# A change to a kernel

A Trainium2 kernel in raw Bass. Each change is traced through the code before it is run; then its result is given, and at the end why.

## The inputs

From the reference program:

~~~python
kernel_name = 'mk_hybrid_d1_jaxref_r8_91c56b'
~~~

The reference program's inputs, by name, type and shape:

~~~text
L0_attn_a_x: float32 [16, 256, 128]
L0_attn_a_W_attn: float32 [128, 384]
L0_attn_a_W_proj: float32 [128, 128]
L0_attn_b_W_in: float32 [128, 512]
L0_attn_b_conv_w: float32 [4, 1, 256]
L0_attn_b_conv_b: float32 [256]
L0_attn_b_W_x: float32 [256, 96]
L0_attn_b_W_dt: float32 [64, 256]
L0_attn_b_b_dt: float32 [256]
L0_attn_b_A_log: float32 [256, 16]
L0_attn_b_D: float32 [256]
L0_attn_b_W_out: float32 [256, 128]
L0_ffn_w_freq_real: float32 [128, 128]
L0_ffn_w_freq_imag: float32 [128, 128]
L0_ffn_bias: float32 [128]
~~~

## The kernel

This version passes the check below. Parts that the changes do not touch are left out, as marked.

~~~python
from contextlib import ExitStack
import numpy as np
import concourse.bass as bass
from concourse import mybir
F32 = mybir.dt.float32
BF16 = mybir.dt.bfloat16
ALU = mybir.AluOpType
ACT = mybir.ActivationFunctionType
AX = mybir.AxisListType
P = 128
B, T, C = 16, 256, 128
TT = T // P
NH, HS, NL = 16, 8, 64
NP = NH // 2
POOLED = T // NL
NITER = 6
ZC = NL + HS
VC = HS + 1
DI, DT = 256, 2
# ... lines 20 to 28 stand in the diff
LN_MOST = 2.0 ** 62
TAB = {}
_at = 0
for _name, _n in (("ident", P), ("halfsum", P), ("cos", P), ("sin", P), ("nsin", P), ("icos", P),
                  ("insin", P), ("headmask", NH), ("part1", 1), ("part2", 1), ("eps", 1), ("one", 1)):
    TAB[_name] = (_at, _at + _n)
    _at += _n
TABW = _at
def shape_tables():
    tab = np.zeros((P, TABW), np.float32)
    p = np.arange(P)
    angle = 2 * np.pi * (np.outer(p, p) % C) / C
    def put(name, a):
        tab[:, TAB[name][0]:TAB[name][1]] = a
# ... lines 43 to 58 left out
class Link:
    def __init__(self, sem, per_batch):
        self.sem, self.per_batch = sem, per_batch
    def start(self, b):
        self.base, self.n = b * self.per_batch, 0
    def __call__(self, eng, ins):
        self.n += 1
        ins.then_inc(self.sem, 1)
        eng.wait_ge(self.sem, self.base + self.n)
def hybrid_layer_kernel(nc, x, W_attn, W_proj, W_in, conv_w, conv_b, W_x, W_dt, b_dt, A_log, D, W_out,
                        w_re, w_im, bias, tab, pick, out):
    ctx = ExitStack()
    with ctx:
# ... lines 72 to 99 left out
        xin = sb("xin", [P, TT, C])
        a_xn = sb("a_xn", [P, TT, C])
# ... lines 102 to 168 left out
        PS = ctx.enter_context(nc.psum_tensor("PS", [P, 8, 512], F32))
        names = """weights_in tables_in x_in xres_in x_out
            pick_cast expA negA_ready convw_ready wx3_ready filled zeros_ready fT_ps fT_sb ffnM_ps ffnM_sb
            a_xn_ready a_xT_ps a_xT_ready v_ps v_ready qk_ps qk_ready qz_ready kz_ready lm_ready
            K_ps K_sub K_exp K_ready N_ps N_max N_exp NT_ps NT_act NT_dve nv_ps w_ready
            cs_ps Y0_ps YZ_ready L_ps L_sub L_exp LT_ps LT_act LT_dve
            heads_go sq_ps A_ready M_ready H_ready cube_ps zp_ready
            y_ps y_ready yT_ps yT_ready proj_ps x1_ready x1b_ready f_xn_ready f_xT_ps f_xT_ready f_ps x2_ready
            m_xn_ready m_xT_ps m_xT_ready conv_ps conv_out res_ps res_out gate_exp gate_cut gate_ready u_ready
            dlr_ps dlr_ready bc_ps bc_hi bc_ready dt_ps abs_read max_ready sp_ready delta_ready du_ready uD_ready sres_ready x2b_ready
            b_ps c_ps c_ready dA_ready dBu_ready h_ready hc_ready hs_ready y_acc ym_ready out_ps x3_ready x3b_ready
            g_xn_ready g_xT_ps g_xT_ready g_ps x4_ready""".split()
        S = {n: sem(n) for n in names}
        var_ready = [sem(f"var_ready{n}") for n in range(4)]
        rs0_ready = [sem(f"rs0_ready{n}") for n in range(4)]
        dve_link = [Link(sem(f"dve_link{n}"), k) for n, k in enumerate(DVE_LINKS)]
        act_link = [Link(sem(f"act_link{n}"), k) for n, k in enumerate(ACT_LINKS)]
        NW = 15
        block = ctx.enter_context(nc.Block())
        def pipeline(eng, *stages):
            def turn_of_loop(i, lowest, highest):
                for slot in range(SLOTS):
# ... lines 191 to 201 stand in the diff
        @block.sync
        def _(sp):
            def tokens(ap, b):
                return ap[bass.ds(b, 1), :, :].rearrange("b (t p) c -> p (b t) c", p=P)
            def load_x(b):
                sp.dma_start(xin[:, :, :], tokens(x, b)).then_inc(S["x_in"], 16)
            def load_residual(b):
                sp.dma_start(xres[:, :, :], tokens(x, b)).then_inc(S["xres_in"], 16)
            def store(b):
                sp.wait_ge(S["x4_ready"], b + 1)
                sp.dma_start(tokens(out, b), x4[:, :, :]).then_inc(S["x_out"], 16)
            sp.dma_start(tb[:, :], tab).then_inc(S["tables_in"], 16)
            load_x(0)
            sp.dma_start(wqkv[:, :], W_attn).then_inc(S["weights_in"], 16)
# ... lines 216 to 234 left out
            def turn_of_loop(i, with_store):
                if not isinstance(i, int) or i < B + 1:
                    if not isinstance(i, int) or i > 1:
                        sp.wait_ge(S["x1_ready"], i - 1)
                    if not isinstance(i, int) or i > 3:
                        sp.wait_ge(S["x_out"], 16 * (i - 3))
                    if not isinstance(i, int) or i > 0:
                        load_residual(i - 1)
                if not isinstance(i, int) or i < B - 1:
                    sp.wait_ge(S["a_xn_ready"], i + 1)
                    load_x(i + 1)
                if with_store:
                    store(i - 3)
            for i in range(4):
                turn_of_loop(i, i == 3)
            with sp.Fori(4, B - 1) as i:
                turn_of_loop(i, True)
            for i in range(B - 1, B + 3):
                turn_of_loop(i, True)
            sp.wait_ge(S["x_out"], 16 * B)
        @block.tensor
        def _(pe):
# ... lines 257 to 272 left out
            def turn(src, bank, done):
                for t in range(TT):
                    mm = pe.transpose(bank[:, t * P:(t + 1) * P], src[:, t, :], ident)
                mm.then_inc(done, 1)
            def project(xT, w, bank, done):
                for t in range(TT):
                    mm = pe.matmul(bank[:, t * C:(t + 1) * C], xT[:, t * P:(t + 1) * P], w,
                                   start=True, stop=True)
                mm.then_inc(done, 1)
            def by_head(bank, lhs, rhs, c0, done):
                order = [(s, 4 * s + p) for p in range(4) for s in range(2)]
                order += [(1 - s, 4 * s + p) for p in range(4) for s in range(2)]
                pe.sem_inc(S["heads_go"], 1)
                for s, q in order:
                    h = slice(s * NL, (s + 1) * NL)
                    mm = pe.matmul(pairs(bank)[h, q, c0:ZC], lhs[h, q, 0:NL], rhs[h, q, c0:ZC],
# ... lines 289 to 312 stand in the diff
                        pe.wait_ge(S["NT_act"], 2 * b + 1)
                        pe.wait_ge(S["NT_dve"], 2 * b + 1)
                    for p in range(4):
                        q = 8 * h + 2 * p
# ... lines 317 to 324 stand in the diff
                            mm = pe.transpose(PS[:, t, p * P:(p + 1) * P], EN[:, p, t * P:(t + 1) * P], ident)
                        mm.then_inc(S["NT_ps"], 1)
                if slot == 9:
                    pe.wait_ge(S["K_ready"], b + 1)
                    pe.wait_ge(S["NT_dve"], 2 * b + 2)
                    pe.matmul(PS[:, 1, :], const("halfsum"), Kw[:, :, 0:NL], start=True, stop=True
                              ).then_inc(S["cs_ps"], 1)
                    pe.wait_ge(S["NT_act"], 2 * b + 2)
                    for p in range(NP):
                        for t in range(TT):
                            mm = pe.matmul(PS[:, 0, p * 2 * VC:(p + 1) * 2 * VC], ENT[:, t, p, :],
                                           v1[:, t, 2 * p:2 * p + 2, :], start=(t == 0), stop=(t == TT - 1))
                    mm.then_inc(S["nv_ps"], 1)
# ... lines 338 to 345 stand in the diff
                    else:
                        pe.wait_ge(S["LT_act"], 2 * b + 1)
                        pe.wait_ge(S["LT_dve"], 2 * b + 1)
                    for t in range(TT):
# ... lines 350 to 357 stand in the diff
                            mm = pe.transpose(PS[:, t, p * P:(p + 1) * P],
                                              EL[:, t, 2 * p:2 * p + 2, :], ident)
                        mm.then_inc(S["LT_ps"], 1)
            def inverse(b, slot):
                j, cube = slot // 2, slot % 2
                if j < NITER and not cube:
                    pe.wait_ge(S["YZ_ready"], b * NITER + j + 1)
                    if j == 0 and (not isinstance(b, int) or b > 0):
                        pe.wait_ge(S["x2_ready"], b)
                    by_head(2, Yz, Yz, 0, S["sq_ps"])
                if j < NITER and cube:
                    pe.wait_ge(S["M_ready"], b * NITER + j + 1)
                    by_head(2, Az, Mr, NL if j == NITER - 1 else 0, S["cube_ps"])
                if slot == 12:
                    pe.wait_ge(S["zp_ready"], b + 1)
                    pe.wait_ge(S["LT_act"], 2 * b + 2)
                    pe.wait_ge(S["LT_dve"], 2 * b + 2)
                    for t in range(TT):
                        for p in range(NP):
                            at = (t * NP + p) * 2 * VC
                            mm = pe.matmul(PS[:, 2, at:at + 2 * VC], ELT[:, t, p, :], zp[:, p, :],
                                           start=True, stop=True)
                    mm.then_inc(S["y_ps"], 1)
                if slot == 13:
                    pe.wait_ge(S["y_ready"], b + 1)
                    turn(yat[:, :, :, :].rearrange("p t h d -> p t (h d)"), PS[:, 3, :], S["yT_ps"])
# ... lines 384 to 428 stand in the diff
                                       start=True, stop=True)
                    mm.then_inc(S["dt_ps"], 1)
            def sums(b, slot):
                k = NU - 1 if slot == 11 else UNIT_AT.get(slot, 0) - 1
                if k >= 0:
                    pe.wait_ge(S["hs_ready"], b * NU + k + 1)
                    pe.matmul(PS[:, 7, :], ident, hs[:, k % 2, :, :], start=(k == 0), stop=(k == NU - 1)
                              ).then_inc(S["y_acc"], 1)
            def scans(b, slot):
                if slot in UNIT_AT:
                    k = UNIT_AT[slot]
                    if k == 0:
                        pe.wait_ge(S["bc_ready"], b + 1)
                        if not isinstance(b, int) or b > 0:
# ... lines 443 to 462 left out
                if slot == 15:
                    pe.wait_ge(S["g_xn_ready"], b + 1)
                    turn(g_xn, PS[:, 6, :], S["g_xT_ps"])
# ... lines 466 to 468 left out
            pipeline(pe, (1, inverse), (3, scans), (0, softmaxes), (2, inner), (3, sums))
        @block.scalar
        def _(act):
# ... lines 472 to 474 left out
            def first_rstd(b, n):
                act.wait_ge(var_ready[n], b + 1)
                act_link[n](act, act.activation(rs[n][:, 0, :], mv[n][:, :, 1], ACT.Ln, bias=const("eps")))
                act.activation(rs[n][:, 1, :], rs[n][:, 0, :], ACT.Exp, scale=-0.5).then_inc(rs0_ready[n], 1)
            act.wait_ge(S["weights_in"], 16 * NW)
            act.wait_ge(S["tables_in"], 16)
            act.activation(negA[:, :, :], negA[:, :, :], ACT.Exp).then_inc(S["expA"], 1)
            act.wait_ge(S["expA"], 1)
            act.activation(negA[:, :, :], negA[:, :, :], ACT.Copy, scale=-1.0).then_inc(S["negA_ready"], 1)
            act.activation(pick_s[:, :, :], pick_f[:, :].rearrange("p (n m) -> p n m", m=P), ACT.Copy
                           ).then_inc(S["pick_cast"], 1)
            act.wait_ge(S["fT_ps"], 1)
            copy(fT[:, :, :], PS[:, 0, 0:2 * P].rearrange("p (a m) -> p a m", m=P)).then_inc(S["fT_sb"], 1)
            act.wait_ge(S["ffnM_ps"], 1)
# ... lines 489 to 525 stand in the diff
            def inverse(b, slot):
                j, cube = slot // 2, slot % 2
                if slot == 0:
                    act_link[1].start(b)
                if j < NITER and not cube:
                    act.wait_ge(S["sq_ps"], b * NITER + j + 1)
                    copy(Az[:, :, :], pairs(2)[:, :, 0:ZC]).then_inc(S["A_ready"], 1)
                if slot == 13:
                    act.wait_ge(S["yT_ps"], b + 1)
# ... lines 535 to 541 stand in the diff
                bank, link = PS[:, 4, :], act_link[2]
# ... lines 543 to 583 stand in the diff
                                   ).then_inc(S["sp_ready"], 1)
            def copy_c(b, slot):
                if slot == 0:
                    act_link[3].start(b)
                if slot in UNIT_AT:
                    k = UNIT_AT[slot]
                    if k >= 2:
                        act.wait_ge(S["hs_ready"], b * NU + k - 1)
                    act.wait_ge(S["c_ps"], b * NU + k + 1)
                    copy(c_sb[:, k % 2, :, :], PS[:, 6, :].rearrange("p (n t) -> p n t", t=T)
                         ).then_inc(S["c_ready"], 1)
                if slot == 0:
                    decay(b, 0)
                if slot == 13:
                    first_rstd(b, 3)
                if slot == 15:
                    act.wait_ge(S["g_xT_ps"], b + 1)
                    copy(g_xT[:, :], PS[:, 6, 0:T]).then_inc(S["g_xT_ready"], 1)
            def decay(b, k):
                if k == 0:
                    act.wait_ge(S["delta_ready"], b + 1)
                if k >= 2:
                    act.wait_ge(S["h_ready"], b * NU + k - 1)
                for d in range(DT):
                    for n in range(NQ):
                        ins = act.activation(dA[:, k % 2, d, n, 1:T], delta[:, d, 1:T], ACT.Exp,
                                             scale=negA[:, d, NQ * k + n:NQ * k + n + 1])
                ins.then_inc(S["dA_ready"], 1)
# ... lines 612 to 618 stand in the diff
            pool.memset(dA[:, :, :, :, :], 0.0)
            pool.memset(xpT[:, :], 0.0)
            pool.memset(v1[:, :, :, :], 1.0).then_inc(S["filled"], 1)
            pool.wait_ge(S["filled"], 1)
            pool.memset(zp[0:NL, :, HS], YS)
            pool.memset(zp[NL:P, :, VC + HS], YS).then_inc(S["zeros_ready"], 1)
            def biased(b, dst, src, ready, done):
                pool.wait_ge(ready, b + 1)
# ... lines 627 to 633 stand in the diff
                                       ).then_inc(S["kz_ready"], 1)
            def inverse(b, slot):
# ... lines 636 to 646 stand in the diff
                                       ).then_inc(S["delta_ready"], 1)
# ... lines 648 to 654 stand in the diff
                                       ).then_inc(S["sres_ready"], 1)
            def scans(b, slot):
                if slot in UNIT_AT:
                    k = UNIT_AT[slot]
                    pool.wait_ge(S["h_ready"], b * NU + k + 1)
                    pool.wait_ge(S["c_ready"], b * NU + k + 1)
                    pool.tensor_tensor(hc[:, :, :, :].rearrange("p d n t -> p d (n t)"),
                                       hst[:, k % 2, :, :, :].rearrange("p d n t -> p d (n t)"),
                                       c_sb[:, k % 2, :, :].rearrange("p n t -> p (n t)").unsqueeze(1)
                                       .broadcast_to([P, DT, NQ * T]), ALU.mult).then_inc(S["hc_ready"], 1)
                    pool.wait_ge(S["hc_ready"], b * NU + k + 1)
                    if k >= 2:
                        pool.wait_ge(S["y_acc"], b * NU + k - 1)
                    pool.tensor_tensor(hs[:, k % 2, :, :], hc[:, :, 0, :], hc[:, :, 1, :], ALU.add
# ... lines 669 to 674 left out
            pipeline(pool, (1, inverse), (3, scans), (2, inner), (0, softmaxes))
        @block.vector
        def _(dve):
# ... lines 678 to 687 left out
            def statistics(n, src):
                for t in range(TT):
                    ins = dve.bn_stats(st[n][:, t, :], src[:, t, :])
                dve_link[n](dve, ins)
                dve.memset(pause[:, :], 0.0)
                for t in range(TT):
                    ins = dve.bn_aggr(mv[n][:, t, :], st[n][:, t, :])
                ins.then_inc(var_ready[n], 1)
            def normalise(b, n, src, dst, done):
                link, r = dve_link[n], rs[n]
                dve.wait_ge(rs0_ready[n], b + 1)
                link(dve, dve.tensor_tensor(r[:, 2, :], r[:, 1, :], r[:, 1, :], ALU.mult))
                link(dve, dve.scalar_tensor_tensor(out=r[:, 3, :], in0=mv[n][:, :, 1], scalar=EPS,
                                                   in1=r[:, 2, :], op0=ALU.add, op1=ALU.mult))
                link(dve, dve.tensor_scalar(r[:, 2, :], r[:, 3, :], -0.5, 1.5, ALU.mult, ALU.add))
                link(dve, dve.tensor_tensor(r[:, 3, :], r[:, 2, :], r[:, 1, :], ALU.mult))
                for t in range(TT):
                    ins = dve.tensor_scalar(dst[:, t, :], src[:, t, :], mv[n][:, t, 0:1], r[:, 3, t:t + 1],
                                            ALU.subtract, ALU.mult)
                ins.then_inc(done, 1)
            def spread(ap, n):
                return ap.unsqueeze(2).broadcast_to([ap.shape[0], ap.shape[1], n])
# ... lines 710 to 729 stand in the diff
                                      AX.X, ALU.add).then_inc(S["lm_ready"], 1)
                    dve.wait_ge(S["lm_ready"], b + 1)
# ... lines 732 to 757 stand in the diff
                if slot == 9:
                    dve.wait_ge(S["cs_ps"], b + 1)
                    link(dve, dve.tensor_reduce(den[:, :], PS[:, 1, :].rearrange("p (q m) -> p q m", m=NL),
                                                AX.X, ALU.max))
                    dve.reciprocal(rden[:, :], den[:, :])
                    dve.wait_ge(S["nv_ps"], b + 1)
                    nv = PS[:, 0, 0:NP * 2 * VC].rearrange("p (q c) -> p q c", c=2 * VC)
                    for s in range(2):
                        h = slice(s * NL, (s + 1) * NL)
                        ins = dve.reciprocal(rsumN[h, :], nv[h, :, s * VC + HS])
                    link(dve, ins)
                    for s in range(2):
                        h = slice(s * NL, (s + 1) * NL)
                        ins = dve.tensor_tensor(Kw[h, :, NL:ZC], nv[h, :, s * VC:s * VC + HS],
                                                spread(rsumN[h, :], HS), ALU.mult)
                    ins.then_inc(S["w_ready"], 1)
                if slot == 10:
                    dve.wait_ge(S["Y0_ps"], b + 1)
                    if not isinstance(b, int) or b > 0:
# ... lines 777 to 791 stand in the diff
            def inverse(b, slot):
                j, cube, last = slot // 2, slot % 2, slot // 2 == NITER - 1
                c0 = NL if last else 0
                if slot == 0:
                    dve_link[1].start(b)
                    dve.wait_ge(S["YZ_ready"], b * NITER + 1)
                if j < NITER and not cube:
                    dve.wait_ge(S["A_ready"], b * NITER + j + 1)
                    if j > 0:
                        dve.wait_ge(S["YZ_ready"], b * NITER + j + 1)
                    for dst, part, ready in ((Mr, -1.0 / 7.0, "M_ready"), (Hz, -15.0 / 13.0, "H_ready")):
                        dve.scalar_tensor_tensor(out=dst[:, :, c0:ZC], in0=Az[:, :, c0:ZC], scalar=part / YS,
                                                 in1=Yz[:, :, c0:ZC], op0=ALU.mult, op1=ALU.add
                                                 ).then_inc(S[ready], 1)
# ... lines 806 to 817 left out
                                                 in1=pairs(2)[:, :, 0:ZC], op0=ALU.mult, op1=ALU.add
                                                 ).then_inc(S["YZ_ready"], 1)
                if slot == 12:
                    dve.wait_ge(S["y_ps"], b + 1)
                    yp = PS[:, 2, 0:TT * NH * VC].rearrange("p (t c) -> p t c", c=VC)
                    dve_link[1](dve, dve.reciprocal(rsumL[:, :], yp[:, :, HS]))
                    dve.tensor_tensor(yat[:, :, :, :].rearrange("p t h d -> p (t h) d"), yp[:, :, 0:HS],
                                      spread(rsumL[:, :], HS), ALU.mult).then_inc(S["y_ready"], 1)
                if slot == 14:
                    dve.wait_ge(S["proj_ps"], b + 1)
                    dve.wait_ge(S["xres_in"], 16 * b + 16)
                    add_rows(x1, xres, PS[:, 2, :], S["x1_ready"])
                    dve.wait_ge(S["x1_ready"], b + 1)
# ... lines 831 to 837 stand in the diff
            def inner(b, slot):
                bank, link = PS[:, 4, :], dve_link[2]
                if slot == 0:
                    link.start(b)
                    dve.wait_ge(S["x2_ready"], b + 1)
# ... lines 843 to 875 stand in the diff
                    dve.wait_ge(S["x2b_ready"], b + 1)
            def scans(b, slot):
                link = dve_link[3]
                if slot == 0:
                    link.start(b)
                    dve.wait_ge(S["du_ready"], b + 1)
                if slot in UNIT_AT:
                    k = UNIT_AT[slot]
                    dve.wait_ge(S["b_ps"], b * NU + k + 1)
                    if k >= 2:
                        dve.wait_ge(S["h_ready"], b * NU + k - 1)
                    dve.tensor_tensor(dBu[:, k % 2, :, :, :],
                                      PS[:, 5, :].rearrange("p (n t) -> p n t", t=T).unsqueeze(1)
# ... lines 889 to 899 left out
                if slot == 12:
# ... lines 901 to 903 left out
                    link(dve, dve.tensor_tensor(ysum[:, :, :], uD[:, :, :],
                                                PS[:, 7, :].rearrange("p (d t) -> p d t", t=T), ALU.add))
                    dve.tensor_tensor(ym[:, :, :], ysum[:, :, :], sres[:, :, :], ALU.mult
                                      ).then_inc(S["ym_ready"], 1)
                if slot == 13:
                    dve.wait_ge(S["out_ps"], b + 1)
                    add_rows(x3, x2b, PS[:, 5, :], S["x3_ready"])
                    dve.wait_ge(S["x3_ready"], b + 1)
                    statistics(3, x3)
                if slot == 14:
                    normalise(b, 3, x3, g_xn, S["g_xn_ready"])
                if slot == 16:
                    dve.wait_ge(S["g_ps"], b + 1)
                    dve.wait_ge(S["x3b_ready"], b + 1)
# ... lines 918 to 924 stand in the diff
        'L0_attn_b_D', 'L0_attn_b_W_out', 'L0_ffn_w_freq_real', 'L0_ffn_w_freq_imag', 'L0_ffn_bias']
def kernel(**inputs):
    import numpy as _np
    import concourse.bacc as _bacc
    from concourse import mybir as _mybir
    from concourse.bass_utils import run_bass_kernel_spmd as _run
    nc = _bacc.Bacc("TRN2", target_bir_lowering=False, num_devices=1)
    tab, pick = shape_tables()
    arrays, args = {}, []
    for name, a in [(n, inputs[n]) for n in _INS] + [("tab", tab), ("pick", pick)]:
        a = _np.ascontiguousarray(a)
        arrays[f"in_{name}"] = a
        args.append(nc.dram_tensor(f"in_{name}", a.shape, _mybir.dt.from_np(a.dtype), kind="ExternalInput").ap())
    args.append(nc.dram_tensor("out_x", (B, T, C), F32, kind="ExternalOutput").ap())
# ... lines 939 to 941 left out
~~~

## The check

Each version is built for the chip and then run in the instruction-level simulator with its race detector on. The run must end, and the outputs must be finite and agree with the reference within bounds. A version can fail by a data race, a semaphore race, a deadlock, NaN or inf, wrong values, a read of memory that it has not written, or a refusal by the build. The simulator fills memory that was never written with NaN and refuses most reads of bytes that still belong to an earlier tile.

## Change 1, to the kernel above

~~~diff
--- before.py
+++ after.py
@@ -20,9 +20,9 @@
 NS, RK, KC = 16, 64, 4
 NQ = 2
 NU = NS // NQ
-SLOTS = 17
+SLOTS = 18
 UNIT_AT = {0: 0, 1: 1, 3: 2, 4: 3, 6: 4, 7: 5, 9: 6, 10: 7}
-DVE_LINKS = (12, 6, 7, 6)
+DVE_LINKS = (5, 6, 7, 6, 7)
 ACT_LINKS = (1, 1, 3, 1)
 EPS = 1e-5
 YS = 1.75 ** 0.5
@@ -191,11 +191,11 @@
                     for n, stage in stages:
                         if lowest <= n <= highest:
                             stage(i - n, slot)
-            for i in range(3):
-                turn_of_loop(i, 0, i)
-            with eng.Fori(3, B) as i:
-                turn_of_loop(i, 0, 3)
-            for i in range(B, B + 3):
+            for i in range(-1, 3):
+                turn_of_loop(i, -1, i)
+            with eng.Fori(3, B - 1) as i:
+                turn_of_loop(i, -1, 3)
+            for i in range(B - 1, B + 3):
                 turn_of_loop(i, i - B + 1, 3)
         def pairs(bank):
             return PS[:, bank:bank + 2, :].rearrange("p e (q m) -> p (e q) m", m=P)
@@ -289,24 +289,24 @@
                                    start=True, stop=True)
                 mm.then_inc(done, 1)
             def softmaxes(b, slot):
-                if slot == 1:
+                if slot == 0:
                     pe.wait_ge(S["a_xn_ready"], b + 1)
                     turn(a_xn, PS[:, 0, :], S["a_xT_ps"])
-                if slot == 2:
+                if slot == 1:
                     pe.wait_ge(S["a_xT_ready"], b + 1)
                     project(a_xT, wqkv[:, 2 * C:3 * C], PS[:, 1, :], S["v_ps"])
                     for n in range(2):
                         mm = pe.matmul(PS[:, 0, n * T:(n + 1) * T], wqkv[:, n * C:(n + 1) * C], a_xT[:, :],
                                        start=True, stop=True)
                     mm.then_inc(S["qk_ps"], 1)
-                if slot == 4:
+                if slot == 3:
                     pe.wait_ge(S["qz_ready"], b + 1)
                     for p in range(NP):
                         mm = pe.matmul(PS[:, 0, p * NL:(p + 1) * NL], qz[:, 2 * p:2 * p + 2, :], klu[:, :],
                                        start=True, stop=True)
                     mm.then_inc(S["K_ps"], 1)
-                if slot in (5, 7):
-                    h = (slot - 5) // 2
+                if slot in (4, 6):
+                    h = (slot - 4) // 2
                     if h == 0:
                         pe.wait_ge(S["K_sub"], b + 1)
                     else:
@@ -317,8 +317,8 @@
                         mm = pe.matmul(PS[:, p // 2, p % 2 * T:(p % 2 + 1) * T], qz[:, q:q + 2, :],
                                        qkT[:, 1, :], start=True, stop=True)
                     mm.then_inc(S["N_ps"], 1)
-                if slot in (6, 8):
-                    h = (slot - 6) // 2
+                if slot in (5, 7):
+                    h = (slot - 5) // 2
                     pe.wait_ge(S["N_exp"], 2 * b + h + 1)
                     for t in range(TT):
                         for p in range(4):
@@ -338,8 +338,8 @@
                 if slot == 10:
                     pe.wait_ge(S["w_ready"], b + 1)
                     by_head(0, Kw, Kw, 0, S["Y0_ps"])
-                if slot in (11, 13):
-                    h = (slot - 11) // 2
+                if slot in (12, 14):
+                    h = (slot - 12) // 2
                     if h == 0:
                         pe.wait_ge(S["YZ_ready"], b * NITER + 1)
                         pe.wait_ge(S["kz_ready"], b + 1)
@@ -350,8 +350,8 @@
                         mm = pe.matmul(PS[:, t, :], qkT[:, 0, t * P:(t + 1) * P], kz[:, 8 * h:8 * h + 8, :],
                                        start=True, stop=True)
                     mm.then_inc(S["L_ps"], 1)
-                if slot in (12, 14):
-                    h = (slot - 12) // 2
+                if slot in (13, 15):
+                    h = (slot - 13) // 2
                     pe.wait_ge(S["L_exp"], 2 * b + h + 1)
                     for t in range(TT):
                         for p in range(4):
@@ -384,45 +384,45 @@
                 if slot == 14:
                     pe.wait_ge(S["yT_ready"], b + 1)
                     project(yT, wproj[:, :], PS[:, 2, :], S["proj_ps"])
-                if slot == 15:
+                if slot == 16:
                     pe.wait_ge(S["f_xn_ready"], b + 1)
                     turn(f_xn, PS[:, 3, :], S["f_xT_ps"])
-                if slot == 16:
+                if slot == 17:
                     pe.wait_ge(S["f_xT_ready"], b + 1)
                     project(f_xT, ffnM[:, :], PS[:, 2, :], S["f_ps"])
             def inner(b, slot):
                 bank = PS[:, 4, :]
-                if slot == 1:
+                if slot == 2:
                     pe.wait_ge(S["m_xn_ready"], b + 1)
                     turn(m_xn, bank, S["m_xT_ps"])
-                if slot == 2:
+                if slot == 3:
                     pe.wait_ge(S["m_xT_ready"], b + 1)
                     for d in range(DT):
                         for k in range(KC):
                             mm = pe.matmul(bank[:, d * T:(d + 1) * T], wconv[:, k, d * P:(d + 1) * P],
                                            xpT[:, k:k + T], start=(k == 0), stop=(k == KC - 1))
                     mm.then_inc(S["conv_ps"], 1)
-                if slot == 3:
+                if slot == 4:
                     pe.wait_ge(S["conv_out"], b + 1)
                     for d in range(DT):
                         mm = pe.matmul(bank[:, d * T:(d + 1) * T], win[:, DI + d * P:DI + (d + 1) * P],
                                        xpT[:, KC - 1:KC - 1 + T], start=True, stop=True)
                     mm.then_inc(S["res_ps"], 1)
-                if slot == 7:
+                if slot == 8:
                     pe.wait_ge(S["res_out"], b + 1)
                     pe.wait_ge(S["u_ready"], b + 1)
                     for d in range(DT):
                         mm = pe.matmul(bank[0:RK, 0:T], wx[:, d, 0:RK], u[:, d, :],
                                        start=(d == 0), stop=(d == DT - 1))
                     mm.then_inc(S["dlr_ps"], 1)
-                if slot == 8:
+                if slot == 10:
                     pe.wait_ge(S["dlr_ready"], b + 1)
                     for s in range(2):
                         for d in range(DT):
                             mm = pe.matmul(bank[0:3 * NS, s * T:(s + 1) * T], wx3[:, d, s, :, :], u[:, d, :],
                                            start=(d == 0), stop=(d == DT - 1))
                     mm.then_inc(S["bc_ps"], 1)
-                if slot == 9:
+                if slot == 12:
                     pe.wait_ge(S["bc_hi"], b + 1)
                     for d in range(DT):
                         mm = pe.matmul(bank[:, d * T:(d + 1) * T], wdt[:, d * P:(d + 1) * P], dlr[:, :],
@@ -489,37 +489,38 @@
             copy(ffnM[:, :], PS[:, 1, 0:P]).then_inc(S["ffnM_sb"], 1)
             act.wait_ge(S["negA_ready"], 1)
             act.wait_ge(S["zeros_ready"], 1)
+            def prepare(b, slot):
+                if slot == 15:
+                    act_link[0].start(b)
+                    first_rstd(b, 0)
             def softmaxes(b, slot):
                 if slot == 0:
-                    act_link[0].start(b)
-                    first_rstd(b, 0)
-                if slot == 1:
                     act.wait_ge(S["a_xT_ps"], b + 1)
                     copy(a_xT[:, :], PS[:, 0, 0:T]).then_inc(S["a_xT_ready"], 1)
-                if slot == 2:
+                if slot == 1:
                     act.wait_ge(S["qk_ps"], b + 1)
                     copy(qkT[:, :, :], PS[:, 0, :].rearrange("p (a t) -> p a t", a=2)).then_inc(S["qk_ready"], 1)
-                if slot == 4:
+                if slot == 3:
                     act.wait_ge(S["K_sub"], b + 1)
                     act.activation(Kw[:, :, 0:NL], Kw[:, :, 0:NL], ACT.Exp).then_inc(S["K_exp"], 1)
-                if slot in (5, 7):
-                    h = (slot - 5) // 2
+                if slot in (4, 6):
+                    h = (slot - 4) // 2
                     act.wait_ge(S["N_max"], 2 * b + h + 1)
                     for p in range(4):
                         ins = act.activation(EN[:, p, :], PS[:, p // 2, p % 2 * T:(p % 2 + 1) * T], ACT.Exp,
                                              bias=nmaxN[:, 4 * h + p:4 * h + p + 1])
                     ins.then_inc(S["N_exp"], 1)
-                if slot in (6, 8):
-                    h = (slot - 6) // 2
+                if slot in (5, 7):
+                    h = (slot - 5) // 2
                     act.wait_ge(S["NT_ps"], 4 * b + 2 * h + 1)
                     copy(ENT[:, 0, 4 * h:4 * h + 4, :], PS[:, 0, :].rearrange("p (q m) -> p q m", m=P)
                          ).then_inc(S["NT_act"], 1)
-                if slot in (11, 13):
-                    h = (slot - 11) // 2
+                if slot in (12, 14):
+                    h = (slot - 12) // 2
                     act.wait_ge(S["L_sub"], 2 * b + h + 1)
                     act.activation(EL[:, :, :, :], EL[:, :, :, :], ACT.Exp).then_inc(S["L_exp"], 1)
-                if slot in (12, 14):
-                    h = (slot - 12) // 2
+                if slot in (13, 15):
+                    h = (slot - 13) // 2
                     act.wait_ge(S["LT_ps"], 4 * b + 2 * h + 1)
                     copy(ELT[:, 0, 4 * h:4 * h + 4, :], PS[:, 0, :].rearrange("p (q m) -> p q m", m=P)
                          ).then_inc(S["LT_act"], 1)
@@ -535,7 +536,7 @@
                     copy(yT[:, :], PS[:, 3, 0:T]).then_inc(S["yT_ready"], 1)
                 if slot == 14:
                     first_rstd(b, 1)
-                if slot == 15:
+                if slot == 16:
                     act.wait_ge(S["f_xT_ps"], b + 1)
                     copy(f_xT[:, :], PS[:, 3, 0:T]).then_inc(S["f_xT_ready"], 1)
             def inner(b, slot):
@@ -543,41 +544,41 @@
                 if slot == 0:
                     link.start(b)
                     first_rstd(b, 2)
-                if slot == 1:
+                if slot == 2:
                     act.wait_ge(S["m_xT_ps"], b + 1)
                     copy(xpT[:, KC - 1:KC - 1 + T], bank[:, 0:T]).then_inc(S["m_xT_ready"], 1)
-                if slot == 2:
+                if slot == 3:
                     act.wait_ge(S["conv_ps"], b + 1)
                     for d in range(DT):
                         ins = act.activation(vr[:, 0, d, :], bank[:, d * T:(d + 1) * T], ACT.Identity,
                                              bias=convb[:, d:d + 1])
                     ins.then_inc(S["conv_out"], 1)
-                if slot == 3:
+                if slot == 4:
                     act.wait_ge(S["res_ps"], b + 1)
                     copy(vr[:, 1, :, :], bank.rearrange("p (d t) -> p d t", t=T)).then_inc(S["res_out"], 1)
                     act.wait_ge(S["res_out"], b + 1)
                     act.activation(gate[:, :, :, :], vr[:, :, :, :], ACT.Exp, scale=-1.0
                                    ).then_inc(S["gate_exp"], 1)
-                if slot == 5:
+                if slot == 6:
                     act.wait_ge(S["gate_cut"], b + 1)
                     link(act, act.activation(gate[:, :, :, :], gate[:, :, :, :], ACT.Ln, bias=const("one")))
                     act.activation(gate[:, :, :, :], gate[:, :, :, :], ACT.Exp, scale=-1.0
                                    ).then_inc(S["gate_ready"], 1)
-                if slot == 7:
+                if slot == 8:
                     act.wait_ge(S["dlr_ps"], b + 1)
                     copy(dlr[:, :], bank[0:RK, 0:T]).then_inc(S["dlr_ready"], 1)
-                if slot == 8:
+                if slot == 10:
                     act.wait_ge(S["bc_ps"], b + 1)
                     src = bank[0:3 * NS, :].rearrange("p (s t) -> p s t", t=T)
                     copy(bc[:, :, :], src)
                     copy(bch[:, :, :], src).then_inc(S["bc_hi"], 1)
-                if slot == 9:
+                if slot == 12:
                     act.wait_ge(S["dt_ps"], b + 1)
                     for d in range(DT):
                         ins = act.activation(spa[:, d, :], bank[:, d * T:(d + 1) * T], ACT.Abs,
                                              bias=bdt[:, d:d + 1])
                     ins.then_inc(S["abs_read"], 1)
-                if slot == 10:
+                if slot == 13:
                     act.wait_ge(S["abs_read"], b + 1)
                     link(act, act.activation(spa[:, :, :], spa[:, :, :], ACT.Exp, scale=-1.0))
                     act.activation(spa[:, :, :], spa[:, :, :], ACT.Ln, bias=const("one")
@@ -612,7 +613,7 @@
             def decays(b, slot):
                 if slot in UNIT_AT and UNIT_AT[slot] < NU - 1:
                     decay(b, UNIT_AT[slot] + 1)
-            pipeline(act, (1, inverse), (3, copy_c), (0, softmaxes), (2, inner), (3, decays))
+            pipeline(act, (1, inverse), (3, copy_c), (-1, prepare), (0, softmaxes), (2, inner), (3, decays))
         @block.gpsimd
         def _(pool):
             pool.memset(zp[:, :, :], 0.0)
@@ -627,7 +628,7 @@
                 pool.tensor_tensor(dst[:, :, :], src[:, :, :], bias_b[:, :].unsqueeze(1).broadcast_to([P, TT, C]),
                                    ALU.add).then_inc(done, 1)
             def softmaxes(b, slot):
-                if slot == 4:
+                if slot == 3:
                     pool.wait_ge(S["lm_ready"], b + 1)
                     pool.tensor_tensor(kz[:, :, :], lm[:, 1, :].unsqueeze(1).broadcast_to([P, NH, NL]),
                                        const("headmask").unsqueeze(2).broadcast_to([P, NH, NL]), ALU.mult
@@ -636,11 +637,11 @@
                 if slot == 14:
                     biased(b, x1b, x1, S["x1_ready"], S["x1b_ready"])
             def inner(b, slot):
-                if slot == 6:
+                if slot == 7:
                     pool.wait_ge(S["gate_ready"], b + 1)
                     pool.tensor_tensor(u[:, :, :], vr[:, 0, :, :], gate[:, 0, :, :], ALU.mult
                                        ).then_inc(S["u_ready"], 1)
-                if slot == 12:
+                if slot == 14:
                     pool.wait_ge(S["sp_ready"], b + 1)
                     pool.wait_ge(S["max_ready"], b + 1)
                     pool.tensor_tensor(delta[:, :, :], spp[:, :, :], spa[:, :, :], ALU.add
@@ -648,7 +649,7 @@
                     pool.wait_ge(S["delta_ready"], b + 1)
                     pool.tensor_tensor(du[:, :, :], delta[:, :, :], u[:, :, :], ALU.mult
                                        ).then_inc(S["du_ready"], 1)
-                if slot == 13:
+                if slot == 15:
                     if not isinstance(b, int) or b > 0:
                         pool.wait_ge(S["ym_ready"], b)
                     pool.tensor_tensor(sres[:, :, :], vr[:, 1, :, :], gate[:, 1, :, :], ALU.mult
@@ -710,20 +711,25 @@
             def add_rows(dst, src, bank, done):
                 dve.tensor_tensor(dst[:, :, :], src[:, :, :], bank[:, 0:T].rearrange("p (t c) -> p t c", c=C),
                                   ALU.add).then_inc(done, 1)
+            def prepare(b, slot):
+                if slot == 15:
+                    dve_link[0].start(b)
+                    dve.wait_ge(S["x_in"], 16 * b + 16)
+                    statistics(0, xin)
+                if slot == 16:
+                    if not isinstance(b, int) or b > 0:
+                        dve.wait_ge(S["a_xT_ps"], b)
+                    normalise(b, 0, xin, a_xn, S["a_xn_ready"])
             def softmaxes(b, slot):
-                link = dve_link[0]
+                link = dve_link[4]
                 if slot == 0:
                     link.start(b)
-                    dve.wait_ge(S["x_in"], 16 * b + 16)
-                    statistics(0, xin)
                 if slot == 1:
-                    normalise(b, 0, xin, a_xn, S["a_xn_ready"])
-                if slot == 2:
                     dve.wait_ge(S["v_ps"], b + 1)
                     dve.tensor_copy(v1[:, :, :, 0:HS].rearrange("p t h d -> p (t h) d"),
                                     PS[:, 1, 0:T].rearrange("p (t d) -> p t d", d=HS)
                                     ).then_inc(S["v_ready"], 1)
-                if slot == 3:
+                if slot == 2:
                     dve.wait_ge(S["qk_ready"], b + 1)
                     dve.tensor_reduce(lm[:, :, :].rearrange("p a l -> p (a l)"),
                                       qkT[:, :, :].rearrange("p a (l r) -> p (a l) r", r=POOLED),
@@ -732,26 +738,26 @@
                     dve.tensor_scalar(klu[:, :], lm[:, 1, :], 1.0 / POOLED, None, ALU.mult)
                     dve.tensor_tensor(qz[:, :, :], lm[:, 0, :].unsqueeze(1).broadcast_to([P, NH, NL]),
                                       spread(const("headmask"), NL), ALU.mult).then_inc(S["qz_ready"], 1)
-                if slot == 4:
+                if slot == 3:
                     dve.wait_ge(S["K_ps"], b + 1)
                     sc = PS[:, 0, :].rearrange("p (q m) -> p q m", m=NL)
                     link(dve, dve.tensor_reduce(nmaxK[:, :], sc, AX.X, ALU.max, negate=True))
                     dve.tensor_tensor(Kw[:, :, 0:NL], sc, spread(nmaxK[:, :], NL), ALU.add
                                       ).then_inc(S["K_sub"], 1)
-                if slot in (5, 7):
-                    h = (slot - 5) // 2
+                if slot in (4, 6):
+                    h = (slot - 4) // 2
                     dve.wait_ge(S["N_ps"], 2 * b + h + 1)
                     dve.tensor_reduce(nmaxN[:, 4 * h:4 * h + 4],
                                       PS[:, 0:2, :].rearrange("p g (j t) -> p (g j) t", t=T),
                                       AX.X, ALU.max, negate=True).then_inc(S["N_max"], 1)
-                if slot == 5:
+                if slot == 4:
                     dve.wait_ge(S["K_exp"], b + 1)
                     link(dve, dve.tensor_reduce(sumK[:, :], Kw[:, :, 0:NL], AX.X, ALU.add))
                     link(dve, dve.reciprocal(rsumK[:, :], sumK[:, :]))
                     dve.tensor_tensor(Kw[:, :, 0:NL], Kw[:, :, 0:NL], spread(rsumK[:, :], NL), ALU.mult
                                       ).then_inc(S["K_ready"], 1)
-                if slot in (6, 8):
-                    h = (slot - 6) // 2
+                if slot in (5, 7):
+                    h = (slot - 5) // 2
                     dve.wait_ge(S["NT_ps"], 4 * b + 2 * h + 2)
                     dve.tensor_copy(ENT[:, 1, 4 * h:4 * h + 4, :], PS[:, 1, :].rearrange("p (q m) -> p q m", m=P)
                                     ).then_inc(S["NT_dve"], 1)
@@ -777,15 +783,15 @@
                         dve.wait_ge(S["H_ready"], b * NITER)
                     dve.tensor_tensor(Yz[:, :, :], pairs(0)[:, :, 0:ZC], spread(rden[:, :], ZC), ALU.mult
                                       ).then_inc(S["YZ_ready"], 1)
-                if slot in (11, 13):
-                    h = (slot - 11) // 2
+                if slot in (12, 14):
+                    h = (slot - 12) // 2
                     dve.wait_ge(S["L_ps"], 2 * b + h + 1)
                     flat = PS[:, 0:2, :].rearrange("p a (j m) -> p (a j) m", m=NL)
                     link(dve, dve.tensor_reduce(nmaxL[:, :], flat, AX.X, ALU.max, negate=True))
                     dve.tensor_tensor(EL[:, :, :, :].rearrange("p t j m -> p (t j) m"), flat,
                                       spread(nmaxL[:, :], NL), ALU.add).then_inc(S["L_sub"], 1)
-                if slot in (12, 14):
-                    h = (slot - 12) // 2
+                if slot in (13, 15):
+                    h = (slot - 13) // 2
                     dve.wait_ge(S["LT_ps"], 4 * b + 2 * h + 2)
                     dve.tensor_copy(ELT[:, 1, 4 * h:4 * h + 4, :], PS[:, 1, :].rearrange("p (q m) -> p q m", m=P)
                                     ).then_inc(S["LT_dve"], 1)
@@ -831,7 +837,7 @@
                     statistics(1, x1)
                 if slot == 15:
                     normalise(b, 1, x1, f_xn, S["f_xn_ready"])
-                if slot == 16:
+                if slot == 17:
                     dve.wait_ge(S["f_ps"], b + 1)
                     dve.wait_ge(S["x1b_ready"], b + 1)
                     add_rows(x2, x1b, PS[:, 2, :], S["x2_ready"])
@@ -843,33 +849,33 @@
                     statistics(2, x2)
                 if slot == 1:
                     normalise(b, 2, x2, m_xn, S["m_xn_ready"])
-                if slot == 4:
+                if slot == 5:
                     dve.wait_ge(S["gate_exp"], b + 1)
                     dve.tensor_scalar(gate[:, :, :, :], gate[:, :, :, :], LN_MOST, None, ALU.min
                                       ).then_inc(S["gate_cut"], 1)
-                if slot == 9:
+                if slot == 11:
                     dve.wait_ge(S["bc_hi"], b + 1)
                     link(dve, dve.scalar_tensor_tensor(out=bc[:, :, :], in0=bch[:, :, :],
                                                        scalar=const("part1")[0:3 * NS, :], in1=bc[:, :, :],
                                                        op0=ALU.mult, op1=ALU.add))
                     link(dve, dve.tensor_copy(bch[:, :, :], bc[:, :, :]))
-                if slot == 10:
+                if slot == 13:
                     dve.wait_ge(S["abs_read"], b + 1)
                     for d in range(DT):
                         ins = dve.tensor_scalar(spp[:, d, :], bank[:, d * T:(d + 1) * T], bdt[:, d:d + 1], 0.0,
                                                 ALU.add, ALU.max)
                     ins.then_inc(S["max_ready"], 1)
-                if slot == 12:
+                if slot == 14:
                     dve.scalar_tensor_tensor(out=bcs[:, :, :], in0=bch[:, :, :],
                                              scalar=const("part2")[0:3 * NS, :], in1=bc[:, :, :],
                                              op0=ALU.mult, op1=ALU.add).then_inc(S["bc_ready"], 1)
-                if slot == 13:
+                if slot == 15:
                     if not isinstance(b, int) or b > 0:
                         dve.wait_ge(S["ym_ready"], b)
                     for d in range(DT):
                         ins = dve.tensor_scalar(uD[:, d, :], u[:, d, :], dskip[:, d:d + 1], None, ALU.mult)
                     ins.then_inc(S["uD_ready"], 1)
-                if slot == 14:
+                if slot == 15:
                     if not isinstance(b, int) or b > 0:
                         dve.wait_ge(S["x3_ready"], b)
                     dve.tensor_copy(x2b[:, :, :], x2[:, :, :]).then_inc(S["x2b_ready"], 1)
@@ -918,7 +924,7 @@
                     if isinstance(b, int) and b > 0:
                         dve.wait_ge(S["x_out"], 16 * b)
                     add_rows(x4, x3b, PS[:, 5, :], S["x4_ready"])
-            pipeline(dve, (1, inverse), (0, softmaxes), (2, inner), (3, scans))
+            pipeline(dve, (1, inverse), (3, scans), (-1, prepare), (0, softmaxes), (2, inner))
             assert [l.n for l in dve_link] == list(DVE_LINKS)
 _INS = ['L0_attn_a_x', 'L0_attn_a_W_attn', 'L0_attn_a_W_proj', 'L0_attn_b_W_in', 'L0_attn_b_conv_w',
         'L0_attn_b_conv_b', 'L0_attn_b_W_x', 'L0_attn_b_W_dt', 'L0_attn_b_b_dt', 'L0_attn_b_A_log',
~~~

### Trace

1. Hunks in order.
   - Constants: SLOTS 17→18. DVE_LINKS becomes (5,6,7,6,7), which adds semaphore `dve_link4`.
   - `pipeline`: turns run from -1, `Fori(3, B - 1)`, tail `range(B - 1, B + 3)`.
   - PE softmaxes: first slots one earlier (0,1,3,4-7), L/LT at 12-15. Banks 0/1.
   - PE inverse: f steps at 16, 17 (banks 3, 2). PE inner: 2,3,4,8,10,12 (bank 4).
   - ACT: new `prepare` at slot 15 (`first_rstd(b,0)`), same slot shifts, and `prepare` placed before softmaxes.
   - Pool: kz at 3, u at 7, delta/du at 14, sres at 15.
   - DVE: `prepare` at 15/16 with a new wait on `a_xT_ps`; softmaxes use `dve_link[4]`; inner shifted; stage order is now inverse, scans, prepare, softmaxes, inner.

2. Does every batch get each stage once? Turn -1 runs only `prepare(0)`. Turn 0 runs prepare(1) and softmaxes(0). The Fori covers turns 3..14, ending with prepare(15). Turn 15 has lowest = 15-16+1 = 0, so prepare stops and softmaxes(15) runs. Turn 18 has lowest 3, scans(15). The counts are right.

3. Link counts. `dve_link[0]`: statistics 1 + normalise 4 = 5. `dve_link[4]`: nmaxK 1, sumK and rsumK 2, den 1, rsumN 1, nmaxL 2 = 7. The old 12 was 5+7. `act_link[0]` still gets one call per batch. The assert holds.

4. Can `prepare(i+1)` starve for input? SP turn i waits `a_xn_ready` >= i+1 (normalise(i), turn i-1 slot 16), then issues `load_x(i + 1)` before `store(i-3)`. DVE wants `x_in` 16*(i+1)+16 in turn i slot 15. SP's earlier waits, `x1_ready` i-1 and `x_out` 16*(i-3), are met by turn i-1 work. The last load, load_x(15), is in SP turn 14. No cycle.

5. Reuse of a_xn, rs[0], mv[0]. a_xn(b) is written in turn b-1 after `dve.wait_ge(S["a_xT_ps"], b)`, so PE has read a_xn(b-1). mv[0] and rs[0] are rewritten after `x_in`, whose load followed `a_xn_ready`, so the old readers are done.

6. x4 has no `x_out` wait for a symbolic b. In turn i, `xres_in` 16*(i-1)+16 is waited at DVE inverse slot 14, and that load followed SP's wait on `x_out` 16*(i-3). Scans slot 16 comes later on the same queue. The tail b = 12..15 is int and waits directly.

7. PSUM banks 0/1 across the turn boundary. PE softmaxes slot 0 writes bank 0 with `turn(a_xn, PS[:, 0, :], S["a_xT_ps"])` after only `a_xn_ready` b+1. The last earlier user of bank 0 is ACT at slot 15: `copy(ELT[:, 0, 4 * h:4 * h + 4, :], PS[:, 0, :]...)`, h=1, ending in `LT_act`. The last user of bank 1 is DVE's LT copy, also slot 15.
   In the old order ACT ran `first_rstd(b,0)` in slot 0, after its slot 14 copy. So rs0_ready → normalise → `a_xn_ready` carried the copy to PE.
   Now ACT issues `prepare` ahead of softmaxes within slot 15, so rs0_ready fires before that copy. The old chain is gone. Does another chain replace it?

8. Steady turns, i >= 1. ACT inverse slot 16 copies f_xT after the slot 15 LT copy, and the Trainium skill describes ScalarE's queue as strict FIFO. PE slot 17 does `pe.wait_ge(S["f_xT_ready"], b + 1)` before the next turn. That closes turns 1→2 onward.

9. Turn 0→1. Turn 0 has highest = 0, so no inverse runs: no f_xT_ready wait and no x2_ready.
   - PE, end of turn 0: slot 15 waits `L_exp` 2, transposes, raises `LT_ps` to 3 and 4. Slots 16, 17: nothing.
   - PE, turn 1 slot 0: inverse(0) waits `YZ_ready` 1, met at turn 0 slot 10. Its x2_ready wait needs b > 0 and is skipped. by_head writes banks 2/3. Softmaxes(1) then waits `a_xn_ready` 2 and transposes into bank 0.
   - ACT, turn 0 slot 15: first_rstd(1,0), rs0_ready 2, and only then waits `LT_ps` 3 and reads bank 0.
   - DVE: statistics(1); waits `LT_ps` 4, copies bank 1; slot 16 waits `a_xT_ps` 1 and rs0_ready 2, normalises, `a_xn_ready` 2.
   None of PE's waits descends from ACT's bank 0 copy. `LT_act` 2 is first awaited at PE inverse slot 12 of turn 1. Bank 1 is safe, since DVE copies it before normalise. Bank 0 is left with an ACT read and a PE write on all quadrants that nothing orders. The skill says such a pair must be guarded by bank and quadrant with semaphores. In practice the copy probably finishes first, so values would likely survive, but no wait enforces it.

10. Could omitted lines close it? The PE lines inside `softmaxes`, `by_head` and inverse slot 0 are all printed, as is the turn driver; the omitted PE lines 257-272 are before the helpers. `heads_go` is an increment by PE, not a wait.

11. Remaining moves. ELT h=0 is written at slot 13, after PE inverse slot 12 read the old one, via LT_ps. Delta at Pool slot 14 waits `sp_ready`, issued on ACT after the decays through slot 9. du at slot 14 also waits `max_ready`, on DVE after the scans' dBu. vr/gate are read by sres at slot 15; the next ACT write waits `res_ps`, and PE passed sums slot 1 (`hs_ready`, Pool after sres). Bank 4: dlr_ready, bc_hi, then next turn's m_xn_ready order it, with first_rstd(b,2) carrying the ACT reads.

12. Deadlock through the new DVE order? Scans slot 0 needs decay k=0, which ACT issues in copy_c before inner. Scans slot 1 needs decay k=1, which follows ACT inner slot 0, itself fed by DVE inner slot 0, earlier than DVE slot 1. No cycle appears.

13. Weighing: the links, loads and buffer reuse close. The one open pair is PSUM bank 0 between turn 0's second LT copy on ACT and turn 1's a_xn transpose on PE. It exists on every schedule as a missing order, so the race detector is expected to report a data race there before any wrong value appears.

Verdict before the run: it fails with a data race (chance of passing: 17 in 100).

### Result

The version failed with a data race.

~~~text
PsumBankConflict: PSUM bank conflict (core 0): PE WRITE(PS) and the earlier Activation READ(PS) both use PSUM bank 0, partitions 0-31, and nothing orders them: the earlier instruction is Activation instruction #26 and engine PE is only synchronized with Activation instructions through #25.
Prior Instruction I-2561 : ACT Activation wait:S[LT_ps]>=3 out=[dt.float32@ELT_set+512:[[2048, 128], [1, 512]]] in=[dt.float32@PS_set:[[4096, 128], [1, 512]], 0, 1, 0] func=ActivationFunctionType.Copy  update:S[LT_act]++1
Current Instruction I-280 :  PE Matmult wait:S[a_xn_ready]>=2 out=[dt.float32@PS_set:[[4096, 128], [1, 128]]] in=[dt.float32@tb_set:[[916, 128], [1, 128]], dt.float32@a_xn_set:[[256, 128], [1, 128]]] start_tensor_calc=True stop_tensor_calc=True is_transpose=True tile_size=(128, 128) tile_position=(0, 0) 
~~~

## Trying a fix

Steps 7 to 9 found this. PE's `turn(a_xn, PS[:, 0, :], S["a_xT_ps"])`, waiting `a_xn_ready` 2, overwrites bank 0 while Activation #26, the `ELT` copy behind `LT_ps` 3, reads it. PE knows Activation only through #25. PE needs a wait on `LT_act`.

~~~diff
--- before.py
+++ after.py
@@ -292,4 +292,6 @@
                 if slot == 0:
                     pe.wait_ge(S["a_xn_ready"], b + 1)
+                    if not isinstance(b, int) or b > 0:
+                        pe.wait_ge(S["LT_act"], 2 * b)
                     turn(a_xn, PS[:, 0, :], S["a_xT_ps"])
                 if slot == 1:
~~~

Each batch raises `LT_act` twice, so 2 * b counts both copies of batch b - 1, and batch 0 needs no wait. Both copies follow PE transposes of the previous turn, so no cycle forms; the next increment descends from later PE work, so no semaphore race forms. Bank 1 stays ordered, since DVE copies it before `normalise`. What remains is a second fault in the shifted `inner` slots, which the first race could have hidden; the orders recounted there hold. Chance of passing: 87 in 100.

The patched version passed the check.

The run confirms that the wait orders the pair and that no second fault shows in the simulator; the patched version was not run on a chip. The patch cures the fault and keeps the whole change. It gives up only the unordered overlap after turn 0; later turns had this order through `f_xT_ready`. The cause's "while Activation #26 [...] reads it" overstates: the message says "nothing orders them", not that the two overlapped.

## Why change 1 failed

The deciding rule is the message's, and the Trainium skill's PSUM page agrees: two engines on one bank and quadrant need a semaphore between them. The page reports an unarbitrated collision error and wrong read data when they overlap. The hazard is real on a chip; whether the timing there makes them overlap was not run. Before the change, `first_rstd(b, 0)` stood in slot 0, behind the previous turn's slot 14 copy, so `a_xn_ready` implied that copy.

The trace in hindsight. Step 9 decided it, with the lost chain named in step 7 and the gap limited to the first turn boundary in step 8; these three hold.

Step 12 rested partly on left-out lines, since DVE's wait for the decays is not printed. Step 9's "the copy probably finishes first" was a guess and was not tested. The patched version adds a single guarded wait and passes, so it also settles, for the simulator, the doubts over x4 reuse, bank 4, `vr`/`gate` and deadlock in steps 4 to 6, 11 and 12.

To carry over. When work that signals another engine is moved ahead of an access on its queue, to PSUM or to SBUF, check whether another engine's wait relied on that signal to cover the access, and whether some other wait still covers it. Repeat the check for the first turns, where some stages and their waits do not yet run.
